# A change to a kernel

A Trainium2 kernel in raw Bass for eight cores. Each change is traced through the code before it is run; then its result is given, and at the end why.

## The kernel

This version passes the check below.

~~~python
from contextlib import ExitStack
import numpy as np
import concourse.bass as bass
from concourse import mybir
F32 = mybir.dt.float32
F32R = mybir.dt.float32r
BF16 = mybir.dt.bfloat16
I32 = mybir.dt.int32
U16 = mybir.dt.uint16
ALU = mybir.AluOpType
ACT = mybir.ActivationFunctionType
AX = mybir.AxisListType
CORES = 8
P = 128
SETS = 5
BIG = 25
PHASES = (3, 3, 3, 3, 3, 1)
GROUP = 8
OFFSETS = ((0, 3, 11, 29, 0), (0, 2, 9, 14, 1), (0, 2, 6, 22, 15))
PRODUCTS = ((0, 1), (0, 2), (0, 3), (1, 2), (1, 3), (2, 3), (0, 4))
ARRS = len(OFFSETS[0])
KEPT = 3
BLOCKS = len(OFFSETS)
NPROD = len(PRODUCTS)
PROD_RING = 8
BIG_LOW, SMALL_HIGH, SMALL_LOW = 32, 64, 96
LOW_ROWS = P
W1_PIECES = 4
WARM = (6, 6, 6)
SPACE = 160
def pairs_of(nf):
    seen, out = set(), [[None] * BLOCKS for _ in PRODUCTS]
    for t in range(BLOCKS):
        for n, (i, j) in enumerate(PRODUCTS):
            dist = (OFFSETS[t][j] - OFFSETS[t][i]) % nf
            dist = min(dist, nf - dist)
            if dist not in seen:
                seen.add(dist)
                out[n][t] = [((f + OFFSETS[t][i]) % nf, (f + OFFSETS[t][j]) % nf) for f in range(nf)]
    assert seen == set(range(nf // 2 + 1))
    return out
def phase_plan():
    plan, b0, j0 = [], 0, 0
    for groups in PHASES:
        nb = groups * GROUP
        j1 = -(-(b0 + nb) // SETS)
        plan.append((b0, nb, j0, j1 - j0))
        b0, j0 = b0 + nb, j1
    return plan, j0
def small_banks(highs):
    out, f, col = [], 0, 0
    while f < len(highs):
        n = 1
        while n < 3 and f + n < len(highs) and highs[f + n] == highs[f]:
            n += 1
        out.append((f, n, highs[f], col))
        f, col = f + n, col + n * highs[f] * 16
    return out, col
def build(nc, misc_in, idf_in, table, small_in, sels_in, w0_in, w1_in, wt_in, wdense_in, out, highs, NF, D, M1, M2, ND):
    H = P
    KR = BLOCKS * NF
    KG = SETS * BIG
    SMALL = NF - BIG
    NHI = max(highs)
    K1, K2 = M1 // P, M2 // P
    BANKS = 3
    plan, GATHERS = phase_plan()
    NPH = len(PHASES)
    NB = sum(PHASES) * GROUP
    COLS = max(PHASES) * GROUP * D
    GMAX = max(PHASES)
    XF = NF + 1
    HALF_B = GROUP // 2
    HALF_N = HALF_B * XF
    pairs = pairs_of(NF)
    rows = [NF * sum(x is not None for x in blocks) for blocks in pairs]
    banks, SCOLS = small_banks(highs)
    NSB = len(banks)
    HALF_COL = banks[2][3]
    BC = 4
    NBC = -(-SMALL // BC)
    DQ = D // 4
    assert all(x is not None for b, r in zip(pairs, rows) for x in b[:r // NF])
    assert K1 == BANKS + 1 and K2 == 2 and GROUP * D == P and NB == P and COLS <= 448 and GMAX * P <= 512 and GMAX * HALF_N <= 512
    assert NSB == 5 and NBC == 4 and BIG <= 32 and SMALL <= 32 and KG <= P and D == 16
    W_T1, W_T2 = 2 * M1, K1 * M2
    with ExitStack() as ctx:
        def sb(name, shape, dt=F32):
            return ctx.enter_context(nc.sbuf_tensor(name, shape, dt))
        def bank(name):
            return ctx.enter_context(nc.psum_tensor(name, [P, 512], F32))
        def sem(name):
            return ctx.enter_context(nc.semaphore(name))
        misc = sb("misc", [P, GATHERS + 1 + SMALL + 1 + SMALL + HALF_B], I32)
        at = [0]
        def part(n):
            at[0] += n
            return misc[:, at[0] - n:at[0]]
        idx_raw, first_row, ids_b = part(GATHERS), part(1), part(SMALL)
        row_no, number, mask = part(1).bitcast(F32), part(SMALL).bitcast(F32), part(HALF_B).bitcast(F32)
        ids_f = sb("ids_f", [SMALL, NB], I32)
        idx = sb("idx", [P, GATHERS], I32)
        lo_i = sb("lo_i", [SMALL, NB], I32)
        lo_bf = sb("lo_bf", [SMALL, NB], BF16)
        ident_bf = sb("ident_bf", [SMALL, SMALL], BF16)
        hi_i = sb("hi_i", [P, SMALL], I32)
        hi_f = sb("hi_f", [P, SMALL])
        hi_mask = sb("hi_mask", [P, SMALL, NHI])
        onehot = sb("onehot", [P, SMALL, NB])
        small = sb("small", [P, SCOLS])
        masked = [sb(f"masked{k}", [P, n, D, nh]) for k, (f, n, nh, c) in enumerate(banks)]
        es = sb("es", [P, D, 32])
        es_parts = sb("es_parts", [P, 1 + D, 64], F32R)
        xg = sb("xg", [KG, GATHERS, D])
        xg_high = sb("xg_high", [KG, GATHERS, D], F32R)
        xg_low = sb("xg_low", [KG, GATHERS, D], F32R)
        PICKS = SETS * 96
        sels_raw = sb("sels_raw", [P, P + PICKS + ARRS * KR], U16)
        sels = sb("sels", [P, P + PICKS + ARRS * KR], F32R)
        ident = sels[:, 0:P]
        pick_set = sels[0:KG, P:P + PICKS].rearrange("k (s f) -> k s f", f=96)
        sel = sels[:, P + PICKS:P + PICKS + ARRS * KR].rearrange("k (i r) -> k i r", r=KR)
        w0_raw = sb("w0_raw", [KR, 2, NPROD * H])
        w0 = sb("w0", [KR, NPROD * H])
        w1 = sb("w1", [P, NF, H])
        wt = sb("wt", [P, W_T1 + W_T2 + K2 + K2])
        wt1 = wt[:, 0:W_T1].rearrange("p (k n) -> p k n", k=2)
        wt2 = wt[:, W_T1:W_T1 + W_T2].rearrange("p (k n) -> p k n", k=K1)
        wt3 = wt[:, W_T1 + W_T2:W_T1 + W_T2 + K2]
        bt2 = wt[:, W_T1 + W_T2 + K2:W_T1 + W_T2 + 2 * K2]
        dense = sb("dense", [ND + 1, M1 + NB])
        wdense = dense[:, 0:M1]
        dense_t = dense[:, M1:M1 + NB]
        x_parts = sb("x_parts", [P, NB * D], F32R)
        arr = [[sb(f"arr{i}_{p}", [KR, COLS]) for i in range(KEPT)] for p in range(2)]
        prod = sb("prod", [KR, PROD_RING, COLS])
        h1_t = sb("h1_t", [P, GMAX, H])
        xd = [sb(f"xd{p}", [P, GMAX, HALF_B, XF]) for p in range(2)]
        g_sb = sb("g_sb", [H, XF, NB])
        z2 = sb("z2", [H, NB])
        m1 = sb("m1", [P, K1, NB])
        m2 = sb("m2", [P, K2, NB])
        y = sb("y", [1, NB])
        warm = sb("warm", [P, 512], BF16)
        spacer = sb("spacer", [P, GATHERS, SPACE])
        b_x = bank("b_x")
        b_arr = [bank(f"b_arr{i}") for i in range(BANKS)]
        b_l1 = [bank(f"b_l1_{i}") for i in range(2)]
        b_g = [bank(f"b_g{s}") for s in range(2)]
        x_t_out = b_x[:, 0:GMAX * XF].rearrange("p (g f) -> p g f", f=XF)
        b_bc = b_l1 + b_g
        b_small = b_arr + [b_x, b_l1[0]]
        b_str = [b_l1[1], b_g[0], b_g[1], b_arr[0]]
        b_z, b_m1, b_m2, b_y = b_l1[NPH % 2], b_arr + [b_x], b_g, b_l1[(NPH - 1) % 2]
        s_warm = sem("warm_ready")
        s_ids = sem("ids_loaded")
        s_idf = sem("small_ids_loaded")
        s_idx = sem("idx_ready")
        s_small_in = [sem(f"small_tables_loaded{i}") for i in range(2)]
        s_sel_in = sem("selections_loaded")
        s_w0 = sem("w0_loaded")
        s_w1 = sem("w1_loaded")
        s_wt = sem("mlp_weights_loaded")
        s_gather = [sem(f"gathered{p}") for p in range(NPH)]
        s_es0 = sem("es_cleared")
        s_idbf = sem("bf16_identity_ready")
        s_lo = sem("low_ids_ready")
        s_hi = sem("high_mask_ready")
        s_bc = sem("low_ids_spread")
        s_oh = sem("onehot_ready")
        s_rows = sem("small_rows_looked_up")
        s_masked = sem("small_rows_masked")
        s_es = sem("small_fields_ready")
        s_str = sem("small_fields_transposed")
        s_eshi = sem("small_fields_high_ready")
        s_eslo = sem("small_fields_low_ready")
        s_sxa = sem("small_x_copied_by_scalar")
        s_sxv = sem("small_x_copied_by_vector")
        s_idn = sem("identity_and_pick_ready")
        s_sel = sem("selections_ready")
        s_w0r = sem("w0_ready")
        s_ones = sem("xd_ones_ready")
        s_ghi = sem("gathered_high_ready")
        s_glo = sem("gathered_low_ready")
        s_pk = sem("x_picked")
        s_x = sem("x_ready")
        s_arr = sem("arrangement_made")
        s_kept = sem("arrangement_kept")
        s_prod = sem("product_ready")
        s_l1 = sem("product_used")
        s_htc = sem("h1_t_ready")
        s_xt = sem("x_transposed")
        s_xd = sem("xd_ready")
        s_g = sem("g_done")
        s_gc = sem("g_ready")
        s_gc_last = sem("last_g_half_ready")
        s_l2 = sem("layer2_done")
        s_z2 = sem("z2_ready")
        s_m1 = sem("mlp1_done")
        s_m1c = sem("m1_ready")
        s_m2 = sem("mlp2_done")
        s_m2c = sem("m2_second_half_ready")
        s_m2v = sem("m2_first_half_ready")
        s_m3 = sem("mlp3_done")
        s_y = sem("y_ready")
        s_out = sem("out_stored")
        block = ctx.enter_context(nc.Block())
        def cols_of(p):
            return plan[p][1] * D
        def x_cols(p):
            return slice(plan[p][0] * D, plan[p][0] * D + cols_of(p))
        def picked(p):
            c0 = plan[p][0] % SETS * D
            return slice(c0, c0 + cols_of(p))
        def g_out(p, s):
            b0, nb, G = plan[p][0], plan[p][1], PHASES[p]
            dst = g_sb[:, :, b0:b0 + nb].rearrange("q f (g s c) -> q g s c f", s=2, c=HALF_B)[:, :, s]
            return dst, b_g[s][:, 0:G * HALF_N].rearrange("q (g c f) -> q g c f", c=HALF_B, f=XF)
        def small_x(k):
            return (x_parts[SMALL_HIGH:P, :].rearrange("r (b d) -> r d b", d=D)[:, k * DQ:(k + 1) * DQ, :],
                    b_str[k][SMALL_HIGH:P, :].rearrange("r (d b) -> r d b", d=DQ))
        @block.sync
        def _(sp):
            sp.dma_start(misc[:, :], misc_in).then_inc(s_ids, 16)
            for i, c, c1 in ((0, 0, HALF_COL), (1, HALF_COL, SCOLS)):
                sp.dma_start(small[:, c:c1], small_in[:, c:c1]).then_inc(s_small_in[i], 16)
            sp.dma_start(sels_raw[:, :], sels_in).then_inc(s_sel_in, 16)
            sp.dma_start(w0_raw[:, :, :], w0_in).then_inc(s_w0, 16)
            f0 = 0
            for p in range(W1_PIECES):
                sp.wait_ge(s_gather[p], 16 * plan[p][3])
                f1 = NF * (p + 1) // W1_PIECES
                sp.dma_start(w1[:, f0:f1, :], w1_in[:, f0:f1, :]).then_inc(s_w1, 16)
                f0 = f1
            sp.dma_start(wt[:, :], wt_in).then_inc(s_wt, 16)
            sp.dma_start(dense[:, :], wdense_in).then_inc(s_wt, 16)
            sp.wait_ge(s_y, 1)
            sp.dma_start(out.rearrange("n o -> o n"), y[:, :]).then_inc(s_out, 16)
            sp.wait_ge(s_out, 16)
        @block.gpsimd
        def _(pool):
            pool.memset(es[:, :, :], 0.0).then_inc(s_es0, 1)
            pool.memset(es_parts[:, 0, :].bitcast(F32), 0.0).then_inc(s_es0, 1)
            pool.wait_ge(s_idx, 1)
            for p, (b0, nb, j0, jn) in enumerate(plan):
                for j in range(j0, j0 + jn):
                    pool.indirect_dma_start(xg[:, j, :], None, table,
                                            bass.IndirectOffsetOnAxis(ap=idx[0:KG, j:j + 1], axis=0)).then_inc(s_gather[p], 16)
                    pool.memset(spacer[:, j, :], 0.0)
        @block.vector
        def _(dve):
            dve.memset(warm[:, :], 0.0).then_inc(s_warm, 1)
            dve.wait_ge(s_ids, 16)
            dve.tensor_tensor(idx[:, :], idx_raw, first_row.broadcast_to([P, GATHERS]), ALU.add).then_inc(s_idx, 1)
            dve.tensor_scalar(ident_bf[:, :], number[0:SMALL, :], row_no[0:SMALL, :], None, ALU.is_equal).then_inc(s_idbf, 1)
            dve.wait_ge(s_idf, 16)
            dve.tensor_scalar(lo_i[:, :], ids_f[:, :], P - 1, None, ALU.bitwise_and).then_inc(s_lo, 1)
            dve.tensor_scalar(hi_i[:, :], ids_b, 7, None, ALU.logical_shift_right).then_inc(s_hi, 1)
            dve.wait_ge(s_lo, 1)
            dve.tensor_copy(lo_bf[:, :], lo_i[:, :]).then_inc(s_lo, 1)
            dve.wait_ge(s_hi, 1)
            dve.tensor_copy(hi_f[:, :], hi_i[:, :]).then_inc(s_hi, 1)
            dve.wait_ge(s_hi, 2)
            dve.tensor_tensor(hi_mask[:, :, :], hi_f[:, :].unsqueeze(2).broadcast_to([P, SMALL, NHI]),
                              number[:, 0:NHI].unsqueeze(1).broadcast_to([P, SMALL, NHI]), ALU.is_equal).then_inc(s_hi, 1)
            for k in range(NBC):
                dve.wait_ge(s_bc, k + 1)
                f0, f1 = k * BC, min(SMALL, (k + 1) * BC)
                dve.tensor_scalar(onehot[:, f0:f1, :], b_bc[k][:, 0:(f1 - f0) * NB].rearrange("p (f b) -> p f b", b=NB),
                                  row_no, None, ALU.is_equal).then_inc(s_oh, 1)
            def mask_rows(k):
                f, n, nh, c = banks[k]
                dve.wait_ge(s_rows, k + 1)
                if k == 0:
                    dve.wait_ge(s_hi, 3)
                dve.tensor_tensor(masked[k][:, :, :, :], b_small[k][:, 0:n * D * nh].rearrange("p (f d h) -> p f d h", d=D, h=nh),
                                  hi_mask[:, f:f + n, 0:nh].unsqueeze(2).broadcast_to([P, n, D, nh]), ALU.mult).then_inc(s_masked, 1)
            def sum_rows(k):
                f, n, nh, c = banks[k]
                dve.wait_ge(s_masked, k + 1)
                if k == 0:
                    dve.wait_ge(s_es0, 1)
                dve.tensor_reduce(es[:, :, f:f + n].rearrange("p d f -> p f d"), masked[k][:, :, :, :], AX.X, ALU.add).then_inc(s_es, 1)
            mask_rows(0)
            for k in range(1, NSB):
                mask_rows(k)
                sum_rows(k - 1)
            sum_rows(NSB - 1)
            dve.wait_ge(s_eshi, 1)
            dve.tensor_tensor(es_parts[:, 1:, 32:64], es[:, :, :], es_parts[:, 1:, 0:32].bitcast(F32), ALU.subtract).then_inc(s_eslo, 1)
            def split_low(p):
                j0, jn = plan[p][2:]
                dve.wait_ge(s_ghi, p + 1)
                dve.tensor_tensor(xg_low[:, j0:j0 + jn, :], xg[:, j0:j0 + jn, :], xg_high[:, j0:j0 + jn, :].bitcast(F32),
                                  ALU.subtract).then_inc(s_glo, 1)
            split_low(0)
            dve.wait_ge(s_w0, 16)
            dve.tensor_tensor(w0[:, :], w0_raw[:, 0, :], w0_raw[:, 1, :], ALU.add).then_inc(s_w0r, 1)
            for p in range(2):
                dve.tensor_copy(xd[p][:, :, :, NF], mask.unsqueeze(1).broadcast_to([P, GMAX, HALF_B])).then_inc(s_ones, 1)
            def multiply(p, n):
                i, j = PRODUCTS[n]
                N, K, at = cols_of(p), rows[n], NPROD * p + n
                dve.wait_ge(s_kept, KEPT * p + i + 1)
                if i > 0 and j < KEPT:
                    dve.wait_ge(s_kept, KEPT * p + j + 1)
                else:
                    dve.wait_ge(s_arr, ARRS * p + j + 1)
                if at >= PROD_RING:
                    dve.wait_ge(s_l1, at - PROD_RING + 1)
                dve.tensor_tensor(prod[0:K, at % PROD_RING, 0:N], arr[p % 2][i][0:K, 0:N], b_arr[(ARRS * p + j) % BANKS][0:K, 0:N],
                                  ALU.mult).then_inc(s_prod, 1)
            def spread_x(p):
                G = PHASES[p]
                dve.wait_ge(s_xt, p + 1)
                if p >= 2:
                    dve.wait_ge(s_g, p - 1)
                dve.tensor_tensor(xd[p % 2][:, 0:G, :, 0:NF], x_t_out[:, 0:G, 0:NF].unsqueeze(2).broadcast_to([P, G, HALF_B, NF]),
                                  mask.unsqueeze(1).unsqueeze(3).broadcast_to([P, G, HALF_B, NF]), ALU.mult).then_inc(s_xd, 1)
            for k in (1, 3):
                dve.wait_ge(s_str, k + 1)
                dve.tensor_copy(*small_x(k)).then_inc(s_sxv, 1)
            dve.wait_ge(s_ones, 2)
            for p in range(NPH):
                for n in range(3):
                    multiply(p, n)
                spread_x(p)
                multiply(p, 3)
                multiply(p, 4)
                if p + 1 < NPH:
                    split_low(p + 1)
                multiply(p, 5)
                multiply(p, 6)
            dve.wait_ge(s_g, NPH)
            dve.tensor_copy(*g_out(NPH - 1, 1)).then_inc(s_gc_last, 1)
            dve.wait_ge(s_m2, 1)
            dve.tensor_scalar(m2[:, 0, :], b_m2[0][:, 0:NB], bt2[:, 0:1], 0.0, ALU.add, ALU.max).then_inc(s_m2v, 1)
        @block.scalar
        def _(act):
            act.dma_start(ids_f[:, :], idf_in).then_inc(s_idf, 16)
            act.wait_ge(s_sel_in, 16)
            raw, c = sels_raw[:, :].bitcast(BF16), P + PICKS
            act.activation(sels[:, 0:c], raw[:, 0:c], ACT.Copy).then_inc(s_idn, 1)
            act.activation(sels[:, c:], raw[:, c:], ACT.Copy).then_inc(s_sel, 1)
            def split_high(p):
                j0, jn = plan[p][2:]
                act.wait_ge(s_gather[p], 16 * jn)
                act.activation(xg_high[:, j0:j0 + jn, :], xg[:, j0:j0 + jn, :], ACT.Copy).then_inc(s_ghi, 1)
            def copy_x(p):
                act.wait_ge(s_pk, p + 1)
                act.activation(x_parts[0:64, x_cols(p)], b_x[0:64, picked(p)], ACT.Copy).then_inc(s_x, 1)
            def keep(p, i):
                N = cols_of(p)
                if i == 0:
                    act.wait_ge(s_arr, ARRS * p + 1)
                else:
                    act.wait_ge(s_prod, NPROD * p + PRODUCTS.index((0, i)) + 1)
                if p >= 2:
                    act.wait_ge(s_prod, NPROD * (p - 1))
                act.activation(arr[p % 2][i][:, 0:N], b_arr[(ARRS * p + i) % BANKS][0:KR, 0:N], ACT.Copy).then_inc(s_kept, 1)
            def copy_h1_t(p):
                G = PHASES[p]
                act.wait_ge(s_l1, NPROD * (p + 1))
                if p >= 1:
                    act.wait_ge(s_g, p)
                act.activation(h1_t[:, 0:G, :], b_l1[p % 2][:, 0:G * P].rearrange("p (g h) -> p g h", h=P), ACT.Copy).then_inc(s_htc, 1)
            def copy_g(p, halves=2):
                act.wait_ge(s_g, p + 1)
                for s in range(halves):
                    act.activation(*g_out(p, s), ACT.Copy).then_inc(s_gc, 1)
            split_high(0)
            act.wait_ge(s_es, NSB)
            act.activation(es_parts[:, 1:, 0:32], es[:, :, :], ACT.Copy).then_inc(s_eshi, 1)
            for k in (0, 2):
                act.wait_ge(s_str, k + 1)
                act.activation(*small_x(k), ACT.Copy).then_inc(s_sxa, 1)
            for p in range(NPH):
                copy_x(p)
                keep(p, 0)
                if p >= 1:
                    copy_h1_t(p - 1)
                keep(p, 1)
                keep(p, 2)
                if p + 1 < NPH:
                    split_high(p + 1)
                if p >= 1:
                    copy_g(p - 1)
            copy_h1_t(NPH - 1)
            copy_g(NPH - 1, 1)
            act.wait_ge(s_l2, 1)
            act.activation(z2[:, :], b_z[:, 0:NB], ACT.Copy).then_inc(s_z2, 1)
            for k in range(K1):
                act.wait_ge(s_m1, k + 1)
                act.activation(m1[:, k, :], b_m1[k][:, 0:NB], ACT.Relu).then_inc(s_m1c, 1)
            act.wait_ge(s_m2, 2)
            act.activation(m2[:, 1, :], b_m2[1][:, 0:NB], ACT.Relu, bias=bt2[:, 1:2]).then_inc(s_m2c, 1)
            act.wait_ge(s_m3, 1)
            act.activation(y[:, :], b_y[0:1, 0:NB], ACT.Copy).then_inc(s_y, 1)
        @block.tensor
        def _(pe):
            def spare(times, to):
                for _ in range(times):
                    pe.matmul(to[:, :], warm[:, 0:P], warm[:, :], start=True, stop=True)
            def spread_low_ids():
                pe.wait_ge(s_idbf, 1)
                pe.wait_ge(s_lo, 2)
                for k in range(NBC):
                    for f in range(k * BC, min(SMALL, (k + 1) * BC)):
                        m = pe.matmul(b_bc[k][:, f % BC * NB:(f % BC + 1) * NB], ident_bf[:, f:f + 1].broadcast_to([SMALL, P]), lo_bf[:, :],
                                      start=True, stop=True)
                    m.then_inc(s_bc, 1)
            def look_up_small():
                for k, (f, n, nh, c) in enumerate(banks):
                    pe.wait_ge(s_small_in[0 if k < 2 else 1], 16)
                    pe.wait_ge(s_oh, -(-(f + n) // BC))
                    if k == 4:
                        pe.wait_ge(s_oh, 1)
                    w = nh * D
                    for i in range(n):
                        m = pe.matmul(b_small[k][:, i * w:(i + 1) * w], onehot[:, f + i, :], small[:, c + i * w:c + (i + 1) * w],
                                      start=True, stop=True)
                    m.then_inc(s_rows, 1)
            def transpose_small():
                pe.wait_ge(s_idn, 1)
                pe.wait_ge(s_es0, 2)
                pe.wait_ge(s_eslo, 1)
                for k in range(4):
                    for d in range(DQ):
                        two = es_parts[:, k * DQ + d:k * DQ + d + 2, :].rearrange("b d c -> b (d c)")
                        m = pe.matmul(b_str[k][:, d * NB:(d + 1) * NB], two, ident, start=True, stop=True)
                    m.then_inc(s_str, 1)
            def free_bank(at):
                if at < BANKS:
                    return
                q, k = divmod(at - BANKS, ARRS)
                if k < KEPT:
                    pe.wait_ge(s_kept, KEPT * q + k + 1)
                if k > 0:
                    pe.wait_ge(s_prod, NPROD * q + max(n for n, ij in enumerate(PRODUCTS) if ij[1] == k) + 1)
            def pick(p):
                b0, nb, j0, jn = plan[p]
                if p >= 1:
                    pe.wait_ge(s_xd, p)
                pe.wait_ge(s_glo, p + 1)
                first = b0 // SETS
                for s in range(SETS):
                    js = [j for j in range(first, j0 + jn) if b0 <= SETS * j + s < b0 + nb]
                    if not js:
                        continue
                    view = b_x[0:64, 0:6 * SETS * D].rearrange("k (j s d) -> k j s d", s=SETS, d=D)
                    to = view[:, js[0] - first:js[-1] + 1 - first, s, :]
                    pe.matmul(to, pick_set[:, s, 32:96], xg_high[:, js[0]:js[-1] + 1, :], start=True, stop=False)
                    m = pe.matmul(to, pick_set[:, s, 0:64], xg_low[:, js[0]:js[-1] + 1, :], start=False, stop=True)
                m.then_inc(s_pk, 1)
            def arrange(p, i):
                at = ARRS * p + i
                free_bank(at)
                pe.wait_ge(s_x, p + 1)
                N = cols_of(p)
                pe.matmul(b_arr[at % BANKS][0:KR, 0:N], sel[:, i, :], x_parts[:, x_cols(p)], start=True, stop=True).then_inc(s_arr, 1)
            def transpose_x(p):
                c0 = plan[p][0] * D
                pe.wait_ge(s_x, p + 1)
                for g in range(PHASES[p]):
                    m = pe.matmul(x_t_out[:, g, :], x_parts[:, c0 + g * P:c0 + (g + 1) * P], sel[:, 0, 0:XF], start=True, stop=True)
                m.then_inc(s_xt, 1)
            def layer1(p, n):
                if n == 0 and p >= 2:
                    pe.wait_ge(s_htc, p - 1)
                pe.wait_ge(s_prod, NPROD * p + n + 1)
                K, at = rows[n], NPROD * p + n
                for g in range(PHASES[p]):
                    m = pe.matmul(b_l1[p % 2][:, g * H:(g + 1) * H], prod[0:K, at % PROD_RING, g * P:(g + 1) * P], w0[0:K, n * H:(n + 1) * H],
                                  start=(n == 0 and g == 0), stop=(n == NPROD - 1 and g == PHASES[p] - 1))
                m.then_inc(s_l1, 1)
            def contract_d(p):
                pe.wait_ge(s_xd, p + 1)
                pe.wait_ge(s_htc, p + 1)
                if p >= 1:
                    pe.wait_ge(s_gc, 2 * p)
                half = P // 2
                for g in range(PHASES[p]):
                    for s in range(2):
                        r = slice(half * s, half * (s + 1))
                        m = pe.matmul(b_g[s][:, g * HALF_N:(g + 1) * HALF_N], h1_t[r, g, :],
                                      xd[p % 2][r, g, :, :].rearrange("p c f -> p (c f)"), start=True, stop=True)
                m.then_inc(s_g, 1)
            def tower_dense():
                pe.wait_ge(s_wt, 32)
                pe.wait_ge(s_prod, NPROD * NPH)
                pe.wait_ge(s_xd, NPH)
                for k in range(K1):
                    pe.matmul(b_m1[k][:, 0:NB], wdense[:, k * P:(k + 1) * P], dense_t, start=True, stop=False)
            def tower():
                pe.wait_ge(s_w1, 16 * W1_PIECES)
                pe.wait_ge(s_gc, 2 * NPH - 1)
                pe.wait_ge(s_gc_last, 1)
                for f in range(NF):
                    m = pe.matmul(b_z[:, 0:NB], w1[:, f, :], g_sb[:, f, :], start=(f == 0), stop=(f == NF - 1))
                m.then_inc(s_l2, 1)
                for k in range(K1):
                    pe.matmul(b_m1[k][:, 0:NB], wt1[:, 0, k * P:(k + 1) * P], g_sb[:, NF, :], start=False, stop=False)
                pe.wait_ge(s_z2, 1)
                for k in range(K1):
                    pe.matmul(b_m1[k][:, 0:NB], wt1[:, 1, k * P:(k + 1) * P], z2[:, :], start=False, stop=True).then_inc(s_m1, 1)
                for i in range(K1):
                    pe.wait_ge(s_m1c, i + 1)
                    for k in range(K2):
                        m = pe.matmul(b_m2[k][:, 0:NB], wt2[:, i, k * P:(k + 1) * P], m1[:, i, :], start=(i == 0), stop=(i == K1 - 1))
                        if i == K1 - 1:
                            m.then_inc(s_m2, 1)
                for i in range(K2):
                    pe.wait_ge(s_m2v if i == 0 else s_m2c, 1)
                    m = pe.matmul(b_y[0:1, 0:NB], wt3[:, i:i + 1], m2[:, i, :], start=(i == 0), stop=(i == K2 - 1))
                m.then_inc(s_m3, 1)
            pe.wait_ge(s_warm, 1)
            spare(WARM[0], b_x)
            spread_low_ids()
            spare(WARM[1], b_x)
            look_up_small()
            spare(WARM[2], b_l1[1])
            transpose_small()
            pick(0)
            pe.wait_ge(s_sel, 1)
            pe.wait_ge(s_sxa, 2)
            pe.wait_ge(s_sxv, 2)
            for p in range(NPH):
                if p >= 1:
                    pick(p)
                    layer1(p - 1, 4)
                    layer1(p - 1, 5)
                arrange(p, 0)
                arrange(p, 1)
                transpose_x(p)
                if p >= 1:
                    layer1(p - 1, 6)
                arrange(p, 2)
                arrange(p, 3)
                if p == 0:
                    pe.wait_ge(s_w0r, 1)
                layer1(p, 0)
                if p >= 1:
                    contract_d(p - 1)
                layer1(p, 1)
                arrange(p, 4)
                layer1(p, 2)
                layer1(p, 3)
            for n in range(4, NPROD):
                layer1(NPH - 1, n)
            contract_d(NPH - 1)
            tower_dense()
            tower()
def kernel(**inputs):
    import numpy as _np
    import concourse.bacc as _bacc
    from concourse.bass_utils import run_bass_kernel_spmd as _run
    a = {k: _np.asarray(v) for k, v in inputs.items()}
    n, NF = a["ids"].shape
    D = a["tbl_0"].shape[1]
    H = a["L0_rec_W0"].shape[0]
    M1, M2 = a["W_top2"].shape
    ND = a["dense_ctx"].shape[1]
    NB = n // CORES
    KR = BLOCKS * NF
    SMALL = NF - BIG
    plan, gathers = phase_plan()
    f32 = _np.float32
    sizes = [a[f"tbl_{f}"].shape[0] for f in range(NF)]
    order = sorted(range(NF), key=lambda f: -sizes[f])
    ids = a["ids"][:, order]
    tables = [a[f"tbl_{f}"] for f in order]
    highs = [-(-t.shape[0] // P) for t in tables[BIG:]]
    table = _np.concatenate(tables[:BIG], axis=0)
    first = _np.cumsum([0] + [t.shape[0] for t in tables[:BIG - 1]]).astype(_np.int32)
    assert table.shape[0] < 2 ** 24
    blocks = []
    for t, nh in zip(tables[BIG:], highs):
        full = _np.zeros((nh * P, D), f32)
        full[:t.shape[0]] = t
        blocks.append(full.reshape(nh, P, D).transpose(1, 2, 0).reshape(P, D * nh))
    small = _np.concatenate(blocks, axis=1)
    where = _np.minimum(_np.arange(gathers)[None] * SETS + _np.arange(SETS)[:, None], NB - 1)
    pick_set = _np.zeros((P, SETS, 96), f32)
    for s in range(SETS):
        for f in range(BIG):
            pick_set[s * BIG + f, s, 32 + f] = 1
    sel = _np.zeros((P, ARRS, KR), f32)
    assert all(o[0] == 0 for o in OFFSETS)
    for t in range(BLOCKS):
        for f in range(NF):
            for i in range(ARRS):
                field = (f + OFFSETS[t][i]) % NF
                if field < BIG:
                    sel[field, i, t * NF + f] = 1
                    sel[BIG_LOW + field, i, t * NF + f] = 1
                else:
                    sel[SMALL_HIGH + field - BIG, i, t * NF + f] = 1
                    sel[SMALL_LOW + field - BIG, i, t * NF + f] = 1
    w0 = a["L0_rec_W0"].reshape(H, NF, NF).transpose(1, 2, 0)[order][:, order]
    w0_pairs = _np.zeros((KR, 2, NPROD, H), f32)
    for m, parts in enumerate(pairs_of(NF)):
        for t, part in enumerate(parts):
            for f, (p, q) in enumerate(part or []):
                w0_pairs[t * NF + f, 0, m] = w0[p, q]
                if p != q:
                    w0_pairs[t * NF + f, 1, m] = w0[q, p]
    w1 = _np.ascontiguousarray(a["L0_rec_W1"].reshape(H, NF, H)[:, order].transpose(2, 1, 0))
    def by_partition(w):
        return w.reshape(-1, P, w.shape[-1]).transpose(1, 0, 2).reshape(P, -1)
    wt = _np.concatenate([by_partition(a["W_top1"][0:2 * P]), by_partition(a["W_top2"]), by_partition(a["W_top3"]),
                          a["b_top2"].reshape(-1, P).T], axis=1)
    wt1_dense = _np.concatenate([a["W_top1"][2 * P:], a["b_top1"][None]], axis=0)
    half = GROUP // 2
    strips = (_np.arange(P)[:, None] // D % half == _np.arange(half)[None]).astype(f32)
    numbers = _np.concatenate([_np.arange(P, dtype=f32)[:, None], _np.tile(_np.arange(SMALL, dtype=f32)[None], (P, 1)), strips], axis=1)
    sels = _np.concatenate([_np.eye(P, dtype=f32), pick_set.reshape(P, -1), sel.reshape(P, -1)], axis=1)
    sels = _np.ascontiguousarray((_np.ascontiguousarray(sels).view(_np.uint32) >> 16).astype(_np.uint16))
    maps = []
    for c in range(CORES):
        mine = ids[c * NB:(c + 1) * NB].astype(_np.int32)
        idx = _np.zeros((P, gathers + 1 + SMALL), _np.int32)
        idx[:SETS * BIG, :gathers] = mine[where][:, :, :BIG].transpose(0, 2, 1).reshape(SETS * BIG, gathers)
        idx[:SETS * BIG, gathers] = _np.tile(first, SETS)
        idx[:, gathers + 1:] = mine[:, BIG:]
        misc = _np.concatenate([idx, _np.ascontiguousarray(numbers).view(_np.int32)], axis=1)
        dense = _np.concatenate([a["dense_ctx"][c * NB:(c + 1) * NB].T, _np.ones((1, NB), f32)], axis=0)
        maps.append({
            "misc": _np.ascontiguousarray(misc), "idf": _np.ascontiguousarray(mine[:, BIG:].T), "table": table,
            "small": _np.ascontiguousarray(small), "sels": sels, "w0": w0_pairs.reshape(KR, 2, NPROD * H), "w1": w1,
            "wt": _np.ascontiguousarray(wt), "wdense": _np.ascontiguousarray(_np.concatenate([wt1_dense, dense], axis=1)),
        })
    nc = _bacc.Bacc("TRN2", target_bir_lowering=False)
    aps = [nc.dram_tensor(f"in_{k}", v.shape, mybir.dt.from_np(v.dtype), kind="ExternalInput").ap() for k, v in maps[0].items()]
    out = nc.dram_tensor("out_y", (NB, 1), F32, kind="ExternalOutput").ap()
    build(nc, *aps, out, highs, NF, D, M1, M2, ND)
    r = _run(nc, [{f"in_{k}": v for k, v in m.items()} for m in maps], core_ids=list(range(CORES)))
    return _np.concatenate([r.results[c]["out_y"] for c in range(CORES)], axis=0)
~~~

## The check

Each version is built for the chip and then run in the instruction-level simulator with its race detector on. The run must end, and the outputs must be finite and agree with the reference within bounds. A version can fail by a data race, a semaphore race, a deadlock, NaN or inf, wrong values, a read of memory that it has not written, or a refusal by the build. The simulator fills memory that was never written with NaN and refuses most reads of bytes that still belong to an earlier tile.

## Change 1, to the kernel above

~~~diff
--- before.py
+++ after.py
@@ -26,8 +26,9 @@
 BIG_LOW, SMALL_HIGH, SMALL_LOW = 32, 64, 96
 LOW_ROWS = P
 W1_PIECES = 4
-WARM = (6, 6, 6)
+WARM = (6, 12, 4)
 SPACE = 160
+FAR = 2.0 ** 127
 def pairs_of(nf):
     seen, out = set(), [[None] * BLOCKS for _ in PRODUCTS]
     for t in range(BLOCKS):
@@ -51,17 +52,23 @@
     out, f, col = [], 0, 0
     while f < len(highs):
         n = 1
-        while n < 3 and f + n < len(highs) and highs[f + n] == highs[f]:
-            n += 1
+        if highs[f:f + 3] == [highs[f]] * 3:
+            n = 3
         out.append((f, n, highs[f], col))
         f, col = f + n, col + n * highs[f] * 16
     return out, col
-def build(nc, misc_in, idf_in, table, small_in, sels_in, w0_in, w1_in, wt_in, wdense_in, out, highs, NF, D, M1, M2, ND):
+def far_columns(highs, D):
+    cols, c = {}, 0
+    for nh in sorted(set(highs)):
+        cols[nh] = c
+        c += D * nh
+    return cols, c
+def build(nc, misc_in, idf_in, early_in, table, small_in, sels_in, w0_in, w1_in, wt_in, wdense_in, out, highs, NF, D, M1, M2, ND):
     H = P
     KR = BLOCKS * NF
     KG = SETS * BIG
     SMALL = NF - BIG
-    NHI = max(highs)
+    far_cols, NFAR = far_columns(highs, D)
     K1, K2 = M1 // P, M2 // P
     BANKS = 3
     plan, GATHERS = phase_plan()
@@ -82,7 +89,7 @@
     DQ = D // 4
     assert all(x is not None for b, r in zip(pairs, rows) for x in b[:r // NF])
     assert K1 == BANKS + 1 and K2 == 2 and GROUP * D == P and NB == P and COLS <= 448 and GMAX * P <= 512 and GMAX * HALF_N <= 512
-    assert NSB == 5 and NBC == 4 and BIG <= 32 and SMALL <= 32 and KG <= P and D == 16
+    assert NSB == 6 and NBC == 4 and BIG <= 32 and SMALL <= 32 and KG <= P and D == 16
     W_T1, W_T2 = 2 * M1, K1 * M2
     with ExitStack() as ctx:
         def sb(name, shape, dt=F32):
@@ -91,35 +98,37 @@
             return ctx.enter_context(nc.psum_tensor(name, [P, 512], F32))
         def sem(name):
             return ctx.enter_context(nc.semaphore(name))
-        misc = sb("misc", [P, GATHERS + 1 + SMALL + 1 + SMALL + HALF_B], I32)
+        misc = sb("misc", [P, GATHERS + 1 + SMALL + 1 + 32 + HALF_B], I32)
         at = [0]
         def part(n):
             at[0] += n
             return misc[:, at[0] - n:at[0]]
         idx_raw, first_row, ids_b = part(GATHERS), part(1), part(SMALL)
-        row_no, number, mask = part(1).bitcast(F32), part(SMALL).bitcast(F32), part(HALF_B).bitcast(F32)
+        row_no, number, mask = part(1).bitcast(F32), part(32).bitcast(F32), part(HALF_B).bitcast(F32)
         ids_f = sb("ids_f", [SMALL, NB], I32)
         idx = sb("idx", [P, GATHERS], I32)
         lo_i = sb("lo_i", [SMALL, NB], I32)
         lo_bf = sb("lo_bf", [SMALL, NB], BF16)
-        ident_bf = sb("ident_bf", [SMALL, SMALL], BF16)
+        early = sb("early", [P, P + NFAR], U16)
+        ident_bf = early[:, 0:P].bitcast(BF16)
+        far = {nh: early[:, P + c:P + c + D * nh].bitcast(BF16) for nh, c in far_cols.items()}
         hi_i = sb("hi_i", [P, SMALL], I32)
         hi_f = sb("hi_f", [P, SMALL])
-        hi_mask = sb("hi_mask", [P, SMALL, NHI])
+        hi_hot = sb("hi_hot", [P, 3 + 1, 4, 32], BF16)
+        hi_hot_t = sb("hi_hot_t", [P, 3 + 1, NB], BF16)
         onehot = sb("onehot", [P, SMALL, NB])
         small = sb("small", [P, SCOLS])
-        masked = [sb(f"masked{k}", [P, n, D, nh]) for k, (f, n, nh, c) in enumerate(banks)]
-        es = sb("es", [P, D, 32])
+        es = sb("es", [P, D, SMALL])
         es_parts = sb("es_parts", [P, 1 + D, 64], F32R)
         xg = sb("xg", [KG, GATHERS, D])
         xg_high = sb("xg_high", [KG, GATHERS, D], F32R)
         xg_low = sb("xg_low", [KG, GATHERS, D], F32R)
         PICKS = SETS * 96
-        sels_raw = sb("sels_raw", [P, P + PICKS + ARRS * KR], U16)
-        sels = sb("sels", [P, P + PICKS + ARRS * KR], F32R)
-        ident = sels[:, 0:P]
-        pick_set = sels[0:KG, P:P + PICKS].rearrange("k (s f) -> k s f", f=96)
-        sel = sels[:, P + PICKS:P + PICKS + ARRS * KR].rearrange("k (i r) -> k i r", r=KR)
+        sels_raw = sb("sels_raw", [P, PICKS + ARRS * KR], U16)
+        sels = sb("sels", [P, PICKS + ARRS * KR], F32R)
+        ident = sb("ident", [P, P], F32R)
+        pick_set = sels[0:KG, 0:PICKS].rearrange("k (s f) -> k s f", f=96)
+        sel = sels[:, PICKS:PICKS + ARRS * KR].rearrange("k (i r) -> k i r", r=KR)
         w0_raw = sb("w0_raw", [KR, 2, NPROD * H])
         w0 = sb("w0", [KR, NPROD * H])
         w1 = sb("w1", [P, NF, H])
@@ -149,8 +158,9 @@
         b_g = [bank(f"b_g{s}") for s in range(2)]
         x_t_out = b_x[:, 0:GMAX * XF].rearrange("p (g f) -> p g f", f=XF)
         b_bc = b_l1 + b_g
-        b_small = b_arr + [b_x, b_l1[0]]
-        b_str = [b_l1[1], b_g[0], b_g[1], b_arr[0]]
+        b_small = b_arr + b_l1 + [b_x]
+        b_hi = b_x
+        b_str = [b_g[0], b_g[1], b_arr[0], b_arr[1]]
         b_z, b_m1, b_m2, b_y = b_l1[NPH % 2], b_arr + [b_x], b_g, b_l1[(NPH - 1) % 2]
         s_warm = sem("warm_ready")
         s_ids = sem("ids_loaded")
@@ -163,20 +173,22 @@
         s_wt = sem("mlp_weights_loaded")
         s_gather = [sem(f"gathered{p}") for p in range(NPH)]
         s_es0 = sem("es_cleared")
-        s_idbf = sem("bf16_identity_ready")
+        s_early = sem("early_loaded")
         s_lo = sem("low_ids_ready")
-        s_hi = sem("high_mask_ready")
+        s_hi = sem("high_onehot_ready")
+        s_ht = sem("high_onehot_transposed")
+        s_htk = sem("high_onehot_kept")
         s_bc = sem("low_ids_spread")
         s_oh = sem("onehot_ready")
         s_rows = sem("small_rows_looked_up")
-        s_masked = sem("small_rows_masked")
         s_es = sem("small_fields_ready")
         s_str = sem("small_fields_transposed")
         s_eshi = sem("small_fields_high_ready")
         s_eslo = sem("small_fields_low_ready")
         s_sxa = sem("small_x_copied_by_scalar")
         s_sxv = sem("small_x_copied_by_vector")
-        s_idn = sem("identity_and_pick_ready")
+        s_idn = sem("identity_ready")
+        s_pick = sem("pick_ready")
         s_sel = sem("selections_ready")
         s_w0r = sem("w0_ready")
         s_ones = sem("xd_ones_ready")
@@ -216,6 +228,8 @@
             b0, nb, G = plan[p][0], plan[p][1], PHASES[p]
             dst = g_sb[:, :, b0:b0 + nb].rearrange("q f (g s c) -> q g s c f", s=2, c=HALF_B)[:, :, s]
             return dst, b_g[s][:, 0:G * HALF_N].rearrange("q (g c f) -> q g c f", c=HALF_B, f=XF)
+        def hi_at(k):
+            return (0, k) if k < 4 else (3, k - 4)
         def small_x(k):
             return (x_parts[SMALL_HIGH:P, :].rearrange("r (b d) -> r d b", d=D)[:, k * DQ:(k + 1) * DQ, :],
                     b_str[k][SMALL_HIGH:P, :].rearrange("r (d b) -> r d b", d=DQ))
@@ -239,20 +253,24 @@
             sp.wait_ge(s_out, 16)
         @block.gpsimd
         def _(pool):
-            pool.memset(es[:, :, :], 0.0).then_inc(s_es0, 1)
-            pool.memset(es_parts[:, 0, :].bitcast(F32), 0.0).then_inc(s_es0, 1)
+            pool.memset(es_parts[:, :, :].bitcast(F32), 0.0).then_inc(s_es0, 1)
             pool.wait_ge(s_idx, 1)
             for p, (b0, nb, j0, jn) in enumerate(plan):
                 for j in range(j0, j0 + jn):
                     pool.indirect_dma_start(xg[:, j, :], None, table,
                                             bass.IndirectOffsetOnAxis(ap=idx[0:KG, j:j + 1], axis=0)).then_inc(s_gather[p], 16)
-                    pool.memset(spacer[:, j, :], 0.0)
+                    if p >= 1:
+                        pool.memset(spacer[:, j, :], 0.0)
+                if p == 0:
+                    pool.wait_ge(s_sel_in, 16)
+                    raw = sels_raw[:, :].bitcast(BF16)
+                    pool.tensor_copy(sels[:, 0:PICKS], raw[:, 0:PICKS]).then_inc(s_pick, 1)
+                    pool.tensor_copy(sels[:, PICKS:], raw[:, PICKS:]).then_inc(s_sel, 1)
         @block.vector
         def _(dve):
             dve.memset(warm[:, :], 0.0).then_inc(s_warm, 1)
             dve.wait_ge(s_ids, 16)
             dve.tensor_tensor(idx[:, :], idx_raw, first_row.broadcast_to([P, GATHERS]), ALU.add).then_inc(s_idx, 1)
-            dve.tensor_scalar(ident_bf[:, :], number[0:SMALL, :], row_no[0:SMALL, :], None, ALU.is_equal).then_inc(s_idbf, 1)
             dve.wait_ge(s_idf, 16)
             dve.tensor_scalar(lo_i[:, :], ids_f[:, :], P - 1, None, ALU.bitwise_and).then_inc(s_lo, 1)
             dve.tensor_scalar(hi_i[:, :], ids_b, 7, None, ALU.logical_shift_right).then_inc(s_hi, 1)
@@ -261,41 +279,35 @@
             dve.wait_ge(s_hi, 1)
             dve.tensor_copy(hi_f[:, :], hi_i[:, :]).then_inc(s_hi, 1)
             dve.wait_ge(s_hi, 2)
-            dve.tensor_tensor(hi_mask[:, :, :], hi_f[:, :].unsqueeze(2).broadcast_to([P, SMALL, NHI]),
-                              number[:, 0:NHI].unsqueeze(1).broadcast_to([P, SMALL, NHI]), ALU.is_equal).then_inc(s_hi, 1)
+            for k, (f, n, nh, c) in enumerate(banks):
+                block, r = hi_at(k)
+                dve.tensor_tensor(hi_hot[:, block:block + n, r, :], hi_f[:, f:f + n].unsqueeze(2).broadcast_to([P, n, 32]),
+                                  number.unsqueeze(1).broadcast_to([P, n, 32]), ALU.is_equal).then_inc(s_hi, 1)
             for k in range(NBC):
                 dve.wait_ge(s_bc, k + 1)
                 f0, f1 = k * BC, min(SMALL, (k + 1) * BC)
                 dve.tensor_scalar(onehot[:, f0:f1, :], b_bc[k][:, 0:(f1 - f0) * NB].rearrange("p (f b) -> p f b", b=NB),
                                   row_no, None, ALU.is_equal).then_inc(s_oh, 1)
-            def mask_rows(k):
+            def take_rows(k):
                 f, n, nh, c = banks[k]
                 dve.wait_ge(s_rows, k + 1)
-                if k == 0:
-                    dve.wait_ge(s_hi, 3)
-                dve.tensor_tensor(masked[k][:, :, :, :], b_small[k][:, 0:n * D * nh].rearrange("p (f d h) -> p f d h", d=D, h=nh),
-                                  hi_mask[:, f:f + n, 0:nh].unsqueeze(2).broadcast_to([P, n, D, nh]), ALU.mult).then_inc(s_masked, 1)
-            def sum_rows(k):
+                dve.tensor_reduce(es[:, :, f:f + n].rearrange("p d f -> p f d"),
+                                  b_small[k][:, 0:n * D * nh].rearrange("p (f d h) -> p f d h", d=D, h=nh), AX.X, ALU.max).then_inc(s_es, 1)
+            def small_low(k):
                 f, n, nh, c = banks[k]
-                dve.wait_ge(s_masked, k + 1)
-                if k == 0:
-                    dve.wait_ge(s_es0, 1)
-                dve.tensor_reduce(es[:, :, f:f + n].rearrange("p d f -> p f d"), masked[k][:, :, :, :], AX.X, ALU.add).then_inc(s_es, 1)
-            mask_rows(0)
+                dve.wait_ge(s_eshi, k + 1)
+                dve.tensor_tensor(es_parts[:, 1:, 32 + f:32 + f + n], es[:, :, f:f + n], es_parts[:, 1:, f:f + n].bitcast(F32),
+                                  ALU.subtract).then_inc(s_eslo, 1)
+            take_rows(0)
             for k in range(1, NSB):
-                mask_rows(k)
-                sum_rows(k - 1)
-            sum_rows(NSB - 1)
-            dve.wait_ge(s_eshi, 1)
-            dve.tensor_tensor(es_parts[:, 1:, 32:64], es[:, :, :], es_parts[:, 1:, 0:32].bitcast(F32), ALU.subtract).then_inc(s_eslo, 1)
+                take_rows(k)
+                small_low(k - 1)
+            small_low(NSB - 1)
             def split_low(p):
                 j0, jn = plan[p][2:]
                 dve.wait_ge(s_ghi, p + 1)
                 dve.tensor_tensor(xg_low[:, j0:j0 + jn, :], xg[:, j0:j0 + jn, :], xg_high[:, j0:j0 + jn, :].bitcast(F32),
                                   ALU.subtract).then_inc(s_glo, 1)
-            split_low(0)
-            dve.wait_ge(s_w0, 16)
-            dve.tensor_tensor(w0[:, :], w0_raw[:, 0, :], w0_raw[:, 1, :], ALU.add).then_inc(s_w0r, 1)
             for p in range(2):
                 dve.tensor_copy(xd[p][:, :, :, NF], mask.unsqueeze(1).broadcast_to([P, GMAX, HALF_B])).then_inc(s_ones, 1)
             def multiply(p, n):
@@ -320,6 +332,10 @@
             for k in (1, 3):
                 dve.wait_ge(s_str, k + 1)
                 dve.tensor_copy(*small_x(k)).then_inc(s_sxv, 1)
+                if k == 1:
+                    split_low(0)
+            dve.wait_ge(s_w0, 16)
+            dve.tensor_tensor(w0[:, :], w0_raw[:, 0, :], w0_raw[:, 1, :], ALU.add).then_inc(s_w0r, 1)
             dve.wait_ge(s_ones, 2)
             for p in range(NPH):
                 for n in range(3):
@@ -338,10 +354,13 @@
         @block.scalar
         def _(act):
             act.dma_start(ids_f[:, :], idf_in).then_inc(s_idf, 16)
-            act.wait_ge(s_sel_in, 16)
-            raw, c = sels_raw[:, :].bitcast(BF16), P + PICKS
-            act.activation(sels[:, 0:c], raw[:, 0:c], ACT.Copy).then_inc(s_idn, 1)
-            act.activation(sels[:, c:], raw[:, c:], ACT.Copy).then_inc(s_sel, 1)
+            act.dma_start(early[:, :], early_in).then_inc(s_early, 16)
+            act.wait_ge(s_early, 16)
+            act.activation(ident[:, :], ident_bf, ACT.Copy).then_inc(s_idn, 1)
+            act.wait_ge(s_ht, 1)
+            act.activation(hi_hot_t[:, 0:3, :], b_hi[:, 0:3 * NB].rearrange("p (k b) -> p k b", b=NB), ACT.Copy).then_inc(s_htk, 1)
+            r = 32 * (NSB - 4)
+            act.activation(hi_hot_t[0:r, 3, :], b_hi[0:r, 3 * NB:4 * NB], ACT.Copy).then_inc(s_htk, 1)
             def split_high(p):
                 j0, jn = plan[p][2:]
                 act.wait_ge(s_gather[p], 16 * jn)
@@ -368,9 +387,11 @@
                 act.wait_ge(s_g, p + 1)
                 for s in range(halves):
                     act.activation(*g_out(p, s), ACT.Copy).then_inc(s_gc, 1)
+            act.wait_ge(s_es0, 1)
+            for k, (f, n, nh, c) in enumerate(banks):
+                act.wait_ge(s_es, k + 1)
+                act.activation(es_parts[:, 1:, f:f + n], es[:, :, f:f + n], ACT.Copy).then_inc(s_eshi, 1)
             split_high(0)
-            act.wait_ge(s_es, NSB)
-            act.activation(es_parts[:, 1:, 0:32], es[:, :, :], ACT.Copy).then_inc(s_eshi, 1)
             for k in (0, 2):
                 act.wait_ge(s_str, k + 1)
                 act.activation(*small_x(k), ACT.Copy).then_inc(s_sxa, 1)
@@ -402,32 +423,40 @@
                 for _ in range(times):
                     pe.matmul(to[:, :], warm[:, 0:P], warm[:, :], start=True, stop=True)
             def spread_low_ids():
-                pe.wait_ge(s_idbf, 1)
+                pe.wait_ge(s_early, 16)
                 pe.wait_ge(s_lo, 2)
                 for k in range(NBC):
                     for f in range(k * BC, min(SMALL, (k + 1) * BC)):
-                        m = pe.matmul(b_bc[k][:, f % BC * NB:(f % BC + 1) * NB], ident_bf[:, f:f + 1].broadcast_to([SMALL, P]), lo_bf[:, :],
+                        m = pe.matmul(b_bc[k][:, f % BC * NB:(f % BC + 1) * NB], ident_bf[0:SMALL, f:f + 1].broadcast_to([SMALL, P]), lo_bf[:, :],
                                       start=True, stop=True)
                     m.then_inc(s_bc, 1)
+            def transpose_high():
+                pe.wait_ge(s_hi, 2 + NSB)
+                for k in range(3 + 1):
+                    r = 4 if k < 3 else NSB - 4
+                    hot = hi_hot[:, k, 0:r, :].rearrange("b r h -> b (r h)")
+                    m = pe.matmul(b_hi[0:32 * r, k * NB:(k + 1) * NB], hot, ident_bf, start=True, stop=True)
+                m.then_inc(s_ht, 1)
             def look_up_small():
+                pe.wait_ge(s_htk, 2)
                 for k, (f, n, nh, c) in enumerate(banks):
                     pe.wait_ge(s_small_in[0 if k < 2 else 1], 16)
                     pe.wait_ge(s_oh, -(-(f + n) // BC))
-                    if k == 4:
-                        pe.wait_ge(s_oh, 1)
                     w = nh * D
                     for i in range(n):
-                        m = pe.matmul(b_small[k][:, i * w:(i + 1) * w], onehot[:, f + i, :], small[:, c + i * w:c + (i + 1) * w],
-                                      start=True, stop=True)
+                        to = b_small[k][:, i * w:(i + 1) * w]
+                        block, r = hi_at(k)
+                        r *= 32
+                        pe.matmul(to, onehot[:, f + i, :], small[:, c + i * w:c + (i + 1) * w], start=True, stop=False)
+                        m = pe.matmul(to, hi_hot_t[r:r + 32, block + i, :], far[nh][r:r + 32, :], start=False, stop=True)
                     m.then_inc(s_rows, 1)
             def transpose_small():
                 pe.wait_ge(s_idn, 1)
-                pe.wait_ge(s_es0, 2)
-                pe.wait_ge(s_eslo, 1)
+                pe.wait_ge(s_eslo, NSB)
                 for k in range(4):
                     for d in range(DQ):
                         two = es_parts[:, k * DQ + d:k * DQ + d + 2, :].rearrange("b d c -> b (d c)")
-                        m = pe.matmul(b_str[k][:, d * NB:(d + 1) * NB], two, ident, start=True, stop=True)
+                        m = pe.matmul(b_str[k][:, d * NB:(d + 1) * NB], two, ident[:, :], start=True, stop=True)
                     m.then_inc(s_str, 1)
             def free_bank(at):
                 if at < BANKS:
@@ -516,10 +545,12 @@
             pe.wait_ge(s_warm, 1)
             spare(WARM[0], b_x)
             spread_low_ids()
-            spare(WARM[1], b_x)
+            transpose_high()
+            spare(WARM[1], b_arr[0])
             look_up_small()
-            spare(WARM[2], b_l1[1])
+            spare(WARM[2], b_g[1])
             transpose_small()
+            pe.wait_ge(s_pick, 1)
             pick(0)
             pe.wait_ge(s_sel, 1)
             pe.wait_ge(s_sxa, 2)
@@ -567,6 +598,7 @@
     f32 = _np.float32
     sizes = [a[f"tbl_{f}"].shape[0] for f in range(NF)]
     order = sorted(range(NF), key=lambda f: -sizes[f])
+    order = order[:BIG] + order[:BIG - 1:-1]
     ids = a["ids"][:, order]
     tables = [a[f"tbl_{f}"] for f in order]
     highs = [-(-t.shape[0] // P) for t in tables[BIG:]]
@@ -612,9 +644,16 @@
     wt1_dense = _np.concatenate([a["W_top1"][2 * P:], a["b_top1"][None]], axis=0)
     half = GROUP // 2
     strips = (_np.arange(P)[:, None] // D % half == _np.arange(half)[None]).astype(f32)
-    numbers = _np.concatenate([_np.arange(P, dtype=f32)[:, None], _np.tile(_np.arange(SMALL, dtype=f32)[None], (P, 1)), strips], axis=1)
-    sels = _np.concatenate([_np.eye(P, dtype=f32), pick_set.reshape(P, -1), sel.reshape(P, -1)], axis=1)
-    sels = _np.ascontiguousarray((_np.ascontiguousarray(sels).view(_np.uint32) >> 16).astype(_np.uint16))
+    numbers = _np.concatenate([_np.arange(P, dtype=f32)[:, None], _np.tile(_np.arange(32, dtype=f32)[None], (P, 1)), strips], axis=1)
+    far_cols, nfar = far_columns(highs, D)
+    far = _np.zeros((P, nfar), f32)
+    for nh, c in far_cols.items():
+        for r in range(0, P, 32):
+            far[r:r + nh, c:c + D * nh] = -FAR * (1 - _np.tile(_np.eye(nh, dtype=f32), (1, D)))
+    def bf16_bits(x):
+        return _np.ascontiguousarray((_np.ascontiguousarray(x).view(_np.uint32) >> 16).astype(_np.uint16))
+    sels = bf16_bits(_np.concatenate([pick_set.reshape(P, -1), sel.reshape(P, -1)], axis=1))
+    early = bf16_bits(_np.concatenate([_np.eye(P, dtype=f32), far], axis=1))
     maps = []
     for c in range(CORES):
         mine = ids[c * NB:(c + 1) * NB].astype(_np.int32)
@@ -625,7 +664,7 @@
         misc = _np.concatenate([idx, _np.ascontiguousarray(numbers).view(_np.int32)], axis=1)
         dense = _np.concatenate([a["dense_ctx"][c * NB:(c + 1) * NB].T, _np.ones((1, NB), f32)], axis=0)
         maps.append({
-            "misc": _np.ascontiguousarray(misc), "idf": _np.ascontiguousarray(mine[:, BIG:].T), "table": table,
+            "misc": _np.ascontiguousarray(misc), "idf": _np.ascontiguousarray(mine[:, BIG:].T), "early": early, "table": table,
             "small": _np.ascontiguousarray(small), "sels": sels, "w0": w0_pairs.reshape(KR, 2, NPROD * H), "w1": w1,
             "wt": _np.ascontiguousarray(wt), "wdense": _np.ascontiguousarray(_np.concatenate([wt1_dense, dense], axis=1)),
         })
~~~

### Trace

1. Hunks in order.
- Constants: `WARM = (6, 12, 4)`, `FAR = 2.0 ** 127`.
- `small_banks` now makes only triples or singles; `far_columns` is new; `build` gains `early_in`.
- `NSB == 6`; `misc` holds 32 numbers; `early` (U16) holds a bf16 identity and the `far` masks.
- `hi_hot`, `hi_hot_t` are new; `masked`, `hi_mask` are gone; `es` is [P, D, SMALL]; `ident` is split from `sels`.
- `b_small`, `b_str` are remapped; `b_hi` is new. `s_early`, `s_ht`, `s_htk`, `s_pick` are new; `s_idbf`, `s_masked` are gone.
- Pool: one memset of all of `es_parts`, and the `sels` copies. Vector: one-hot highs, `take_rows`, `small_low`, moved `split_low(0)` and `w0`. Scalar: `early` DMA, `ident`, `hi_hot_t`, per-bank high parts.
- PE: `transpose_high`, a two-matmul lookup, moved spares, `s_pick`.
- Host: reversed small order, `far`, `early`.

2. Sizes. The offsets cover the distances 0..19, so NF = 39 satisfies `pairs_of`. Then SMALL = 14 and KR = 117. The old five banks of at most 3 must be 3,3,3,3,2. Six banks of 3 or 1 must be four triples and two singles. `hi_at` needs the singles at k = 4 and 5. The table sizes are not printed. With the old pair at the large end, or with equal heights, the reversed order ends in two singles. `order[:BIG - 1:-1]` runs from index 38 down to 25, which is 14 fields. `ids`, `tables`, `w0` and `w1` all use this order.

3. Is `hi_hot` written before it is read? Banks k = 0..3 write blocks 0..2 at row k; k = 4 and 5 write block 3 at rows 0 and 1. `transpose_high` reads four rows of blocks 0..2 and `NSB - 4` = 2 rows of block 3. No unwritten row is read. `s_hi` counts 1 (`hi_i`), 2 (`hi_f`), then six, so `pe.wait_ge(s_hi, 2 + NSB)` waits for all 8.

4. `hi_hot_t`. The four transposes go to disjoint columns of `b_x` with `start=True` and accumulate nothing. ACT waits `s_ht` and copies 128 rows of blocks 0..2 and 64 rows of block 3. The lookup reads `r:r+32` with r = 0, 32, 64, 96 for triples and 0, 32 for singles: all written. `pe.wait_ge(s_htk, 2)` also keeps PE out of `b_x` until ACT has finished. The spare between writes `b_arr[0]`, a different bank.

5. Could the lookup accumulation lose a partial sum? For each i, `start=True, stop=False` is followed at once by `start=False` on the same columns. The Trainium skill's PSUM page says a first matmul clears the bits of the whole bank, without clearing data. Field i+1 starts after field i is finished, so nothing is overwritten.

6. Values. Far row h holds -2^127 in columns d*nh + h' for h' ≠ h, and zero at h' = h. -2^127 is exact in bf16, since `bf16_bits` drops only zero bits. One row of the one-hot is set, so each sum is value + 0 or about -2^127, both finite. The max over h returns the exact table value. Rows past nh are zero on both sides, so there is no NaN source.

7. Is a K = 32 operand at partition 96 legal? Bank 3 gives `hi_hot_t[96:128, ...]` with `far[nh][96:128, :]`. Both operands start at the same partition. The skill's TensorE page lists start partitions 0/32/64/96 for tiles. Both operands are bf16. A builder limit stricter than that cannot be ruled out from the printed lines.

8. Do row tiles collide in one bank? Within one bank, all small matmuls use one r; they alternate with full 128-row matmuls. The measured collision concerns different row tiles of one tiling mode. Here a full-height matmul occupies the same rows as the 32-row tile, and the skill says matmuls start and complete in program order. Different r values fall in different banks.

9. Bank reuse. Lookups use `b_arr[0..2]`, `b_l1[0]`, `b_l1[1]`, `b_x`. `b_l1[0]` held `b_bc[0]`; bank 3 waits `s_oh` ≥ 12/4 = 3. `b_l1[1]` needs 2 and waits ceil(13/4) = 4. The removed `k == 4` wait is thus covered. `spare(WARM[2], b_g[1])` follows a wait on `s_oh` 4, when Vector has left `b_bc[3]`. `transpose_small` rewrites `b_arr[0]` and `b_arr[1]` after `s_eslo` 6, which follows every `take_rows`. `pick(0)` rewrites `b_x` after the same wait.

10. `es_parts`. Pool clears all of it; ACT waits `s_es0` 1 before its first write. Vector's `small_low(k)` waits `s_eshi` k+1, which follows that ACT wait, so its writes also come after the memset. PE waits `s_eslo` 6 and inherits the chain; the removed `s_es0` 2 is covered. Vector's own reread of `es` is covered too: ACT's increment k+1 came after `s_es` k+1. Neighbouring slices touch disjoint bytes.

11. Could the interleave deadlock? Vector runs take 0, take 1, low 0, up to low 5; ACT handles each bank as `s_es` rises. ACT then does `split_high(0)`, needing only the gathers. PE emits all four transposes before `pick(0)`. Vector does `small_x(1)`, `split_low(0)`, `small_x(3)`. `pick(0)` waits `s_glo` 1 and `s_pick` 1; Pool reaches the copies after issuing gathers and `s_sel_in`. There is no cycle.

12. `sels`. Pool copies SBUF to SBUF, allowed for GpSimd, bf16 to F32R, writing all columns that `pick_set` and `sel` read. PE waits `s_pick` before `pick` and `s_sel` before `arrange`. The Trainium skill does not say anything against this output type on Pool.

13. Moved `w0`: the PE wait on `s_w0r` before `layer1(0, 0)` stays. Map keys put `early` third, as in the signature. `misc` grows to 32 numbers on both sides. Local `block` names sit inside nested functions and do not disturb `@block` decorators. Replacing the masks saves SBUF.

14. Weighing. No certain fault was found. The riskiest new access is the 32-row matmul at partition 96, mixed with an fp32 matmul in one accumulation group; the pairing of `start=True, stop=False` with the immediate `start=False` closes its accumulation. The residual risks are a builder restriction there and the unprinted table sizes. A pass is forecast.

Verdict before the run: it passes the check (chance of passing: 76 in 100).

### Result

The version passed the check.

## Why change 1 passed

A near version failed with a data race:

~~~text
PsumBankConflict: PSUM bank conflict (core 0): PE WRITE(b_arr0) and the earlier PE WRITE(b_arr0) both use PSUM bank 1, partitions 0-31, and nothing orders them: the earlier instruction is PE instruction #38 and engine PE is only synchronized with PE instructions through #24. PSUM collision: two Tensor Engine matmuls from different row tiles (stationary operands at SBUF partitions 0 and 32, tiling mode 32x128) write the same PSUM bank quadrant (partitions 0-127 and 0-127) without ordering. The PE array runs different row tiles of one tiling mode concurrently; on trn2 this is NRT error 1004 (PSUM_COLLISION) at 4 or more fp32 columns per matmul and silently wrong sums at 1-2 columns.
[cut]
~~~

From that version to this one (the hunks that bear on the fault; 3 others are left out):

~~~diff
--- before.py
+++ after.py
@@ -53,6 +53,6 @@
     while f < len(highs):
         n = 1
-        while n < 3 and f + n < len(highs) and highs[f + n] == highs[f]:
-            n += 1
+        if highs[f:f + 3] == [highs[f]] * 3:
+            n = 3
         out.append((f, n, highs[f], col))
         f, col = f + n, col + n * highs[f] * 16
@@ -115,6 +115,6 @@
         hi_i = sb("hi_i", [P, SMALL], I32)
         hi_f = sb("hi_f", [P, SMALL])
-        hi_hot = sb("hi_hot", [P, SMALL, 32], BF16)
-        hi_hot_t = sb("hi_hot_t", [P, NBC, NB], BF16)
+        hi_hot = sb("hi_hot", [P, 3 + 1, 4, 32], BF16)
+        hi_hot_t = sb("hi_hot_t", [P, 3 + 1, NB], BF16)
         onehot = sb("onehot", [P, SMALL, NB])
         small = sb("small", [P, SCOLS])
@@ -159,7 +159,7 @@
         x_t_out = b_x[:, 0:GMAX * XF].rearrange("p (g f) -> p g f", f=XF)
         b_bc = b_l1 + b_g
-        b_small = b_arr + [b_x, b_l1[0]]
+        b_small = b_arr + b_l1 + [b_x]
         b_hi = b_x
-        b_str = [b_l1[1], b_g[0], b_g[1], b_arr[0]]
+        b_str = [b_g[0], b_g[1], b_arr[0], b_arr[1]]
         b_z, b_m1, b_m2, b_y = b_l1[NPH % 2], b_arr + [b_x], b_g, b_l1[(NPH - 1) % 2]
         s_warm = sem("warm_ready")
@@ -229,4 +229,6 @@
             dst = g_sb[:, :, b0:b0 + nb].rearrange("q f (g s c) -> q g s c f", s=2, c=HALF_B)[:, :, s]
             return dst, b_g[s][:, 0:G * HALF_N].rearrange("q (g c f) -> q g c f", c=HALF_B, f=XF)
+        def hi_at(k):
+            return (0, k) if k < 4 else (3, k - 4)
         def small_x(k):
             return (x_parts[SMALL_HIGH:P, :].rearrange("r (b d) -> r d b", d=D)[:, k * DQ:(k + 1) * DQ, :],
@@ -278,6 +280,8 @@
             dve.tensor_copy(hi_f[:, :], hi_i[:, :]).then_inc(s_hi, 1)
             dve.wait_ge(s_hi, 2)
-            dve.tensor_tensor(hi_hot[:, :, :], hi_f[:, :].unsqueeze(2).broadcast_to([P, SMALL, 32]),
-                              number.unsqueeze(1).broadcast_to([P, SMALL, 32]), ALU.is_equal).then_inc(s_hi, 1)
+            for k, (f, n, nh, c) in enumerate(banks):
+                block, r = hi_at(k)
+                dve.tensor_tensor(hi_hot[:, block:block + n, r, :], hi_f[:, f:f + n].unsqueeze(2).broadcast_to([P, n, 32]),
+                                  number.unsqueeze(1).broadcast_to([P, n, 32]), ALU.is_equal).then_inc(s_hi, 1)
             for k in range(NBC):
                 dve.wait_ge(s_bc, k + 1)
@@ -426,12 +432,12 @@
                     m.then_inc(s_bc, 1)
             def transpose_high():
-                pe.wait_ge(s_hi, 3)
-                for k in range(NBC):
-                    hot = hi_hot[:, k * BC:min(SMALL, (k + 1) * BC), :].rearrange("b f h -> b (f h)")
-                    r = 32 * min(BC, SMALL - k * BC)
-                    m = pe.matmul(b_hi[0:r, k * NB:(k + 1) * NB], hot, ident_bf, start=True, stop=True)
+                pe.wait_ge(s_hi, 2 + NSB)
+                for k in range(3 + 1):
+                    r = 4 if k < 3 else NSB - 4
+                    hot = hi_hot[:, k, 0:r, :].rearrange("b r h -> b (r h)")
+                    m = pe.matmul(b_hi[0:32 * r, k * NB:(k + 1) * NB], hot, ident_bf, start=True, stop=True)
                 m.then_inc(s_ht, 1)
             def look_up_small():
-                pe.wait_ge(s_htk, 1)
+                pe.wait_ge(s_htk, 2)
                 for k, (f, n, nh, c) in enumerate(banks):
                     pe.wait_ge(s_small_in[0 if k < 2 else 1], 16)
@@ -440,7 +446,8 @@
                     for i in range(n):
                         to = b_small[k][:, i * w:(i + 1) * w]
-                        r = 32 * ((f + i) % BC)
+                        block, r = hi_at(k)
+                        r *= 32
                         pe.matmul(to, onehot[:, f + i, :], small[:, c + i * w:c + (i + 1) * w], start=True, stop=False)
-                        m = pe.matmul(to, hi_hot_t[r:r + 32, (f + i) // BC, :], far[nh][r:r + 32, :], start=False, stop=True)
+                        m = pe.matmul(to, hi_hot_t[r:r + 32, block + i, :], far[nh][r:r + 32, :], start=False, stop=True)
                     m.then_inc(s_rows, 1)
             def transpose_small():
@@ -592,4 +599,5 @@
     sizes = [a[f"tbl_{f}"].shape[0] for f in range(NF)]
     order = sorted(range(NF), key=lambda f: -sizes[f])
+    order = order[:BIG] + order[:BIG - 1:-1]
     ids = a["ids"][:, order]
     tables = [a[f"tbl_{f}"] for f in order]
~~~

The lookup could most easily have broken on the 32-row matmul that adds `far`. Its operands start at SBUF partition `r`, so `r` selects the row tile.

The near version used `r = 32 * ((f + i) % BC)`. Bank 0 begins with fields 0 and 1, which got `r` = 0 and 32, both writing `b_arr0`; whether it held a third field depends on table sizes that are not printed. The message names stationary operands at partitions 0 and 32, mode 32x128, with nothing ordering the pair. The full-height matmul issued between them did not count as ordering.

This version takes `block, r = hi_at(k)`, so all fields of one bank share one row tile. Banks 0 to 5 use 0, 32, 64, 96, 0 and 32 in `b_arr[0]`, `b_arr[1]`, `b_arr[2]`, `b_l1[0]`, `b_l1[1]` and `b_x`. No bank mixes row tiles of one tiling mode during the lookup. The new `hi_hot` layout has room for four triples followed by two singles, hence the `small_banks` and `order` edits.

One earlier user matters. `spread_low_ids` writes `b_l1[0]` from row tile 0, and bank 3 uses tile 96 there. `pe.wait_ge(s_oh, -(-(f + n) // BC))` waits for 3, after Vector has consumed `b_bc[0]`.

The deciding rule is in the message: different row tiles of one tiling mode must not write one bank quadrant unordered.

The trace in hindsight. Step 8 decided it: "Within one bank, all small matmuls use one r". Recounted, `r` is 0, 32, 64, 96, 0, 32 over six distinct banks. The alternation with full-height matmuls, also cited there, is no protection by itself, as the near version's failure shows. Step 9 supplies the remaining order for `b_l1[0]`: `s_oh` reaches 3 before bank 3.

The pass settles, for the build and simulator, the doubts of steps 7 and 12: the operand at partition 96 and the Pool copy to F32R are accepted. Step 2 rested on unprinted table sizes; the pass confirms six banks, since `assert NSB == 6` held. Step 13's SBUF saving also rested on unprinted heights. Behaviour on a chip: not run.

To carry over. When matmuls over fewer partitions are added to accumulate into a shared PSUM bank, compute each one's start partition: different row tiles of one tiling mode must go to different banks or bank quadrants, or be ordered by a wait or an explicit drain, and a full-height matmul issued between them was not accepted as that order.
